# A change to a kernel

A Trainium2 kernel in raw Bass. Each change is traced through the code before it is run; then its result is given, and at the end why.

## The inputs

From the reference program:

~~~python
kernel_name = 'mk_gps_d1_gnn_r8_47cd07'
~~~

The reference program's inputs, by name, type and shape:

~~~text
x: float32 [6250, 256]
src: int32 [106250]
dst: int32 [106250]
edge_attr_256: float32 [106250, 256]
L0_gnn_weights: float32 [512, 256]
L0_gnn_h_bias: float32 [256]
L0_mix_w_qkv: float32 [256, 768]
L0_mix_b_qkv: float32 [768]
L0_mix_kln_g: float32 [32]
L0_mix_kln_b: float32 [32]
L0_mix_vln_g: float32 [32]
L0_mix_vln_b: float32 [32]
L0_mix_w1: float32 [256, 256]
L0_mix_b1: float32 [256]
L0_mix_w2: float32 [256, 256]
L0_mix_b2: float32 [256]
L0_ffn_Wr: float32 [256, 8]
L0_ffn_br: float32 [8]
L0_ffn_W1: float32 [8, 256, 512]
L0_ffn_b1: float32 [8, 512]
L0_ffn_W2: float32 [8, 512, 256]
L0_ffn_b2: float32 [8, 256]
L0_ffn_gamma: float32 [256]
L0_ffn_beta: float32 [256]
~~~

## The kernel

This version passes the check below. Parts that the changes do not touch are left out, as marked.

~~~python
from contextlib import ExitStack
import concourse.bass as bass
from concourse import mybir
ALU = mybir.AluOpType
ACT = mybir.ActivationFunctionType
AX = mybir.AxisListType.X
F32 = mybir.dt.float32
F32R = mybir.dt.float32r
F16 = mybir.dt.float16
I32 = mybir.dt.int32
U32 = mybir.dt.uint32
ds = bass.ds
P = 128
N = 6250
D = 256
E = 106250
KC = D // P
TN = 125
NT = N // TN
CN = 2 * TN
NC = NT // 2
CW = 256
GT = 10
HT = GT // 2
GE = P * GT
NG = -(-E // GE)
LAST = E - GE
W = 128
PASSES = -(-N // W)
NPAD = PASSES * W + W
HEADS = 8
HC = D // HEADS
GR = 2 * HEADS
EX = 8
F = 512
FC = 2 * F // P
EPS = 1e-5
CAPACITY = float(-(-N * 5 // (4 * EX)))
BLK = 10
GAP = 12000
MASKED = 1.0e6
def fin(it, back=0):
    return it + 3 - back
# ... lines 44 to 46 left out
def gps_layer(nc, x, src_l, dst_l, edges, wgnn, hbias, w_qkv, wq_t, b_qkv, bq_l, kln_g, kln_b, vln_g, vln_b,
              w1, b1_l, w2, b2, wr, br, fw1, fb1_l, fw2, fb2, gamma, beta, out):
    ctx = ExitStack()
    with ctx:
        def alloc(stack):
            return lambda name, shape, dt=F32: stack.enter_context(nc.sbuf_tensor(name, shape, dt))
        def sem(name):
            return ctx.enter_context(nc.semaphore(name))
        table = nc.dram_tensor("xn_table", [N, 2 * D], F16, kind="Internal").ap()
        base_d = nc.dram_tensor("base_rows", [N, D], F32, kind="Internal").ap()
        deg_d = nc.dram_tensor("deg_row", [1, N], F32, kind="Internal").ap()
        sb = alloc(ctx)
        ident = sb("ident", [P, P])
        ones = sb("ones", [P, P])
        r1 = sb("r1", [TN, NT])
        nmr1 = sb("nmr1", [TN, NT])
# ... lines 63 to 73 left out
        e32 = sbe("e32", [P, GT, D])
        e_hi = sbe("e_hi", [P, GT, D], F32R)
        e_lo = sbe("e_lo", [P, GT, D], F32R)
        s32 = sbe("s32", [P, GT, W], F32R)
        s16 = sbe("s16", [P, GT, W], F16)
        ones16 = sbe("ones16", [P, 1], F16)
# ... lines 80 to 106 left out
        bm = sbe("bm", [P, KC])
        brows = sbe("brows", [TN, D])
# ... lines 109 to 111 left out
        xch = sbe("xch", [TN, 2, 2, D])
        xnc = sbe("xnc", [TN, 2, D])
        xt_hi = sbe("xt_hi", [P, KC, CW], F32R)
# ... lines 115 to 118 left out
        hm_hi = sbe("hm_hi", [P, KC, CW], F32R)
        hm_lo = sbe("hm_lo", [P, KC, CW], F32R)
# ... lines 121 to 129 left out
        hm = wstage[:, :, D:D + CW]
# ... lines 131 to 184 left out
        bank = [ctx.enter_context(nc.psum_tensor(f"bank{b}", [P, 512], F32)) for b in range(8)]
        ps_seg = [bank[0], bank[1]]
        ps_t, ps_y, ps_deg, ps_xt, ps_kv, ps_acc = bank[2:8]
# ... lines 188 to 200 left out
        s_id, s_const, s_iota, s_mask, s_d, s_dp, s_rel, s_wprep, s_wsplit = (sem(f"s_{n}") for n in (
            "id", "const", "iota", "mask", "d", "dp", "rel", "wprep", "wsplit"))
        s_e = [[sem(f"s_e{u}{h}") for h in range(2)] for u in range(2)]
        s_gat = [[sem(f"s_gat{u}{h}") for h in range(2)] for u in range(2)]
        s_idx, s_carry, s_fl, s_tp, s_flt, s_pj, s_acc, s_dacc = (sem(f"s_{n}") for n in (
            "idx", "carry", "fl", "tp", "flt", "pj", "acc", "dacc"))
        s_hot, s_ehi, s_hot16, s_elo, s_seg = ([sem(f"s_{n}{h}") for h in range(2)] for n in (
            "hot", "ehi", "hot16", "elo", "seg"))
        s_xl = [sem(f"s_xl{u}") for u in range(2)]
        s_xst, s_xt, s_xhi, s_xlo, s_kvp, s_xc, s_sq, s_ve, s_sd, s_kd, s_kvn, s_kva = (
            sem(f"s_{n}") for n in ("xst", "xt", "xhi", "xlo", "kvp", "xc", "sq", "ve", "sd", "kd", "kvn",
                                    "kva"))
        s_c, s_ca, s_cp = (sem(f"s_{n}") for n in ("c", "ca", "cp"))
        s_mxl = [sem(f"s_mxl{u}") for u in range(2)]
        s_mst, s_mt, s_mhi, s_mlo, s_hp, s_hg, s_hhi, s_hlo, s_mp, s_b1, s_bs, s_bd = (
            sem(f"s_{n}") for n in ("mst", "mt", "mhi", "mlo", "hp", "hg", "hhi", "hlo", "mp", "b1", "bs",
                                    "bd"))
        s_pass, s_sums, s_pz, s_br, s_carry_v = (sem(f"s_{n}") for n in ("pass", "sums", "pz", "br", "carry_v"))
        s_dg, s_bl, s_rw, s_hc, s_np, s_na, s_nd, s_y, s_fs, s_fv, s_rst, s_r2, s_mean = (
            sem(f"s_{n}") for n in ("dg", "bl", "rw", "hc", "np", "na", "nd", "y", "fs", "fv", "rst", "r2", "mean"))
# ... lines 221 to 230 left out
        PAIRS_KV, PAIRS_MIX, PAIRS_REST = NT // 2, NC // 2, (NG - NT - 2 * (NC // 2) - 2) // 2
        G_MIX = NT
        G_ODD = G_MIX + 2 * PAIRS_MIX
        G_REST = G_ODD + 2
        def schedule(eng, body, between, last=None):
            with eng.Fori(0, PAIRS_KV) as i:
                for u in range(2):
                    body(i * 2 + u, u, i, kv=i * 2 + u)
            between()
            with eng.Fori(0, PAIRS_MIX) as i:
                for u in range(2):
                    body(i * 2 + (G_MIX + u), u, i + G_MIX // 2, mix=i * 2 + u)
            body(G_ODD, 0, G_ODD // 2, mix=NC - 1)
            body(G_ODD + 1, 1, G_ODD // 2)
            with eng.Fori(0, PAIRS_REST - 1) as i:
                for u in range(2):
                    body(i * 2 + (G_REST + u), u, i + G_REST // 2)
            for u in range(2):
                (last or body)(NG - 2 + u, u, NG // 2 - 1)
        def general(eng, body, start=None, epilogue=None, last=None):
            eng.wait_ge(s_rel, 1)
            ok = eng.value_load(ok_i[0:1, 0:1], min_val=0, max_val=1)
            with eng.If(ok < 1):
                with eng.Fori(1, PASSES) as k:
                    if start is not None:
                        start(k)
                    with eng.Fori(0, NG // 2 - 1) as i:
                        for u in range(2):
                            body(k * NG + (i * 2 + u), u, k * (NG // 2) + i, g=i * 2 + u)
                    for u in range(2):
                        (last or body)(k * NG + (NG - 2 + u), u, k * (NG // 2) + (NG // 2 - 1), g=NG - 2 + u)
                if epilogue is not None:
                    epilogue(NG * PASSES)
            if epilogue is not None:
                with eng.Else():
                    epilogue(NG)
# ... lines 267 to 275 left out
        def _(sp):
# ... lines 277 to 310 left out
            def load_group(it, u, pair, start, kv, mix):
                rows = edges[ds(start, GE), :].rearrange("(p k) d -> p k d", k=GT)
                if kv is not None:
                    xr = x[ds(kv * TN, TN), :]
                if mix is not None:
                    xr = x[ds(mix * CN, CN), :].rearrange("(t p) d -> p t d", p=TN)
                for h in range(2):
                    part = rows[:, h * HT:(h + 1) * HT, :]
                    sp.wait_ge(s_elo[h], fin(it, 1))
                    sp.dma_start(e32[:, h * HT:(h + 1) * HT, :], part).then_inc(s_e[u][h], 16)
                if kv is not None:
                    sp.wait_ge(s_xst, fin(kv, 2))
                    sp.dma_start(xch[:, u, 0, :], xr).then_inc(s_xl[u], 16)
                if mix is not None:
                    sp.wait_ge(s_bs, fin(mix, 2))
                    sp.dma_start(xch[:, u, :, :], xr).then_inc(s_mxl[u], 16)
            def body(it, u, pair, kv=None, mix=None, g=None):
                load_group(it, u, pair, (it if g is None else g) * GE, kv, mix)
            def last(it, u, pair, g=None):
                load_group(it, u, pair, (NG - 2) * GE if u == 0 else LAST, None, None)
            def between():
                sp.wait_ge(s_xst, NT + 2)
            schedule(sp, body, between, last)
            general(sp, body, last=last)
            sp.wait_ge(s_sums, 1)
            sp.dma_start(deg_d, deg_row[0:1, 0:N]).then_inc(s_dg, 16)
            sp.wait_ge(s_dg, 16)
            sp.dma_start(deg_t[:, :], deg_d.rearrange("o (t p) -> (o t) p", p=TN)).then_inc(s_dg, 16)
            sp.wait_ge(s_bd, 16 * (NC + 1))
            for b in range(NT // BLK):
                rows = base_d[b * BLK * TN:(b + 1) * BLK * TN, :].rearrange("(t p) d -> p t d", p=TN)
                for a, z in ((0, 112), (112, TN)):
                    sp.dma_start(x2[a:z, b * BLK:(b + 1) * BLK, :], rows[a:z]).then_inc(s_bl, 16)
            sp.dma_start(wr_sb[:, :, :], wr.rearrange("(c p) e -> p c e", p=P)).then_inc(s_rw, 16)
            sp.dma_start(rt[0:1, 0, :], br.partition_broadcast(1)).then_inc(s_rw, 16)
# ... lines 346 to 368 left out
        def _(pool):
# ... lines 370 to 372 left out
            pool.affine_select(out=ident[:, :], in_=ident[:, :], compare_op=ALU.not_equal, fill=1.0, base=0,
                               pattern=[[-1, P]], channel_multiplier=1).then_inc(s_id, 1)
            pool.memset(ones16[:, :], 1.0).then_inc(s_const, 1)
            pool.memset(half[:, :], -0.5).then_inc(s_const, 1)
            pool.memset(tab_in[:, :], 1.0).then_inc(s_const, 1)
            pool.iota(iota_i[:, :], [[1, W]], base=0, channel_multiplier=0).then_inc(s_iota, 1)
            pool.memset(block_mask[:, :], 0.0).then_inc(s_mask, 1)
            pool.wait_ge(s_mask, 1)
# ... lines 381 to 398 left out
            def zero(b):
                pool.wait_ge(s_lo16, b + 1)
                pool.memset(zero_blk[:, ds(b, 1), :] if not isinstance(b, int) else zero_blk[:, b:b + 1, :],
                            0.0).then_inc(s_zero, 1)
            pool.wait_ge(s_const, 9)
            for b in range(NT // BLK):
                small(b)
                if b:
                    zero(b - 1)
            zero(NT // BLK - 1)
            for b in range(NT // BLK):
                pool.wait_ge(s_tab[b % 2], 32 * (b // 2 + 1))
            def body(it, u, pair, kv=None, mix=None, g=None):
                g = it if g is None else g
                for h in range(2):
                    a = u * GT + h * HT
                    pool.wait_ge(s_seg[h], fin(it, 2))
                    pool.sem_inc(s_carry, 1)
                    pool.tensor_copy(idx[:, a:a + HT], src_sb[:, ds(g * GT + h * HT, HT)]).then_inc(s_idx, 1)
                    pool.wait_ge(s_idx, it * 2 + (h + 1))
                    pool.sem_inc(s_carry, 1)
                    for k in range(a, a + HT):
                        pool.indirect_dma_start(
                            out=gring[:, k, :], out_offset=None, in_=table,
                            in_offset=bass.IndirectOffsetOnAxis(ap=idx[:, k:k + 1], axis=0),
                        ).then_inc(s_gat[u][h], 16)
# ... lines 425 to 468 left out
        def _(act):
            def copy(o, i):
                return nc.scalar.activation(o, i, ACT.Copy)
# ... lines 472 to 474 left out
            act.sem_inc(s_hot16[1], 2)
            act.sem_inc(s_fl, 1)
            act.sem_inc(s_flt, 1)
            act.sem_inc(s_bd, 16)
            for s in (s_xhi, s_sq, s_sd, s_mhi, s_hg, s_hhi):
                act.sem_inc(s, 2)
            for b in range(NT // BLK):
                act.wait_ge(s_r1, b + 1)
# ... lines 483 to 491 left out
            act.wait_ge(s_wprep, 2)
            copy(wkv_hi[:, :, :], wstage[:, :, :]).then_inc(s_wsplit, 1)
            act.wait_ge(s_w2, 16)
            copy(w2_hi[:, :, :], w2_sb).then_inc(s_ca, 1)
            act.wait_ge(s_const, 9)
            nc.scalar.activation(tab_in[:, 1:2], tab_in[:, 0:1], ACT.Sqrt)
            act.wait_ge(s_pz, 2)
            def flush(it, u):
                act.wait_ge(s_seg[1], fin(it, 1))
                act.wait_ge(s_tp, fin(it, 2))
                copy(fl[:, :], ps_seg[1 - u][:, :]).then_inc(s_fl, 1)
            def flush_t(it):
                act.wait_ge(s_tp, fin(it, 1))
                act.wait_ge(s_pj, fin(it, 2))
                copy(fl_t[:, :, :], ps_t[:, :].rearrange("p (c n) -> p c n", c=4)).then_inc(s_flt, 1)
            def epilogue(it):
                flush(it, 0)
                flush_t(it)
            def body(it, u, pair, kv=None, mix=None, g=None):
                flush(it, u)
                for h in range(2):
                    a, z = h * HT, (h + 1) * HT
                    act.wait_ge(s_e[u][h], 16 * (pair + 1))
                    act.wait_ge(s_seg[h], fin(it, 1))
                    copy(e_hi[:, a:z, :], e32[:, a:z, :]).then_inc(s_ehi[h], 1)
                    act.wait_ge(s_hot[h], fin(it))
                    copy(s16[:, a:z, :], s32[:, a:z, :].bitcast(F32)).then_inc(s_hot16[h], 1)
                    if h == 0:
                        if kv is not None:
                            act.wait_ge(s_xt, fin(kv))
                            act.wait_ge(s_kvp, fin(kv, 1))
                            copy(xt_hi[:, :, 0:TN], ps_xt[:, 0:KC * TN].rearrange("p (c n) -> p c n", c=KC)).then_inc(s_xhi, 1)
                        if mix is not None:
                            act.wait_ge(s_mt, fin(mix))
                            act.wait_ge(s_hp, fin(mix, 1))
                            copy(xt_hi[:, :, 0:CN], ps_xt[:, 0:KC * CN].rearrange("p (c n) -> p c n", c=KC)).then_inc(s_mhi, 1)
                        flush_t(it)
                if kv is not None:
                    act.wait_ge(s_xc, fin(kv))
                    act.wait_ge(s_kva, fin(kv))
                    nc.scalar.activation(kvn, xc, ACT.Square).then_inc(s_sq, 1)
                    act.wait_ge(s_ve, fin(kv))
                    nc.scalar.activation(lnst[:, 2, :], lnst[:, 1, :], ACT.Sqrt).then_inc(s_sd, 1)
                if mix is not None:
                    act.wait_ge(s_hp, fin(mix))
                    act.wait_ge(s_hlo, fin(mix, 1))
                    for f in range(KC):
                        g = nc.scalar.activation(hm[:, f, 0:CN], ps_kv[:, f * CW:f * CW + CN], ACT.Gelu, bias=bm[:, f:f + 1])
                    g.then_inc(s_hg, 1)
                    act.wait_ge(s_hg, fin(mix))
                    act.wait_ge(s_mp, fin(mix, 1))
                    copy(hm_hi[:, :, 0:CN], hm[:, :, 0:CN]).then_inc(s_hhi, 1)
                    act.wait_ge(s_bs, fin(mix))
                    act.dma_start(base_d[ds(mix * CN, CN), :].rearrange("(t p) d -> p t d", p=TN), xnc[:, :, :]).then_inc(s_bd, 16)
            def between():
                nc.scalar.activation(tab_in[:, 2:3], tab_in[:, 0:1], ACT.Gelu)
                act.wait_ge(s_c, 3)
                copy(m_hi[:, :, :], p_sb[:, :, :]).then_inc(s_ca, 1)
            schedule(act, body, between)
            general(act, body, epilogue=epilogue)
            act.wait_ge(s_sums, 1)
            act.wait_ge(s_nd, 2)
            nc.scalar.activation(degs[:, 1, :], degs[:, 0, :], ACT.Sqrt).then_inc(s_na, 1)
# ... lines 555 to 618 left out
        def _(pe):
            pe.sem_inc(s_seg[0], 2)
            pe.sem_inc(s_seg[1], 2)
            pe.sem_inc(s_tp, 1)
            pe.sem_inc(s_pj, 1)
            for s in (s_xt, s_kvp, s_kva, s_mt, s_hp, s_mp):
                pe.sem_inc(s, 2)
            pe.wait_ge(s_id, 2)
            pe.wait_ge(s_const, 9)
            pe.wait_ge(s_d, 2)
            pe.transpose(ps_t[0:NG, 0:P], gmin[:, :], ident[:, :]).then_inc(s_dp, 1)
            pe.wait_ge(s_d, 4)
            pe.matmul(ps_y[:, 0:NG], lhsT=bcol_w[:, :], rhs=ident[0:NG, 0:NG], start=True, stop=True).then_inc(s_dp, 1)
            pe.wait_ge(s_d, 8)
            pe.transpose(ps_t[0:1, 0:P], okc[:, 0:1], ident[:, :]).then_inc(s_dp, 1)
# ... lines 634 to 655 left out
            def epilogue(it):
                transposes(it)
                project(it)
            def edge_part(it, u, h):
                pe.wait_ge(s_hot[h], fin(it))
                pe.wait_ge(s_ehi[h], fin(it))
                if h == 0:
                    pe.wait_ge(s_fl, fin(it, 2))
                for k in slots[h]:
                    pe.matmul(ps_seg[u][:, D:2 * D], lhsT=s32[:, k, :], rhs=e_hi[:, k, :], start=k == 0, stop=False, skip_group_check=True)
                pe.wait_ge(s_elo[h], fin(it))
                for k in slots[h]:
                    pe.matmul(ps_seg[u][:, D:2 * D], lhsT=s32[:, k, :], rhs=e_lo[:, k, :], start=False, stop=k == GT - 1, skip_group_check=True)
                pe.wait_ge(s_hot16[h], fin(it))
                if h == 1:
                    pe.wait_ge(s_dacc, fin(it, 1))
                    for k in range(GT):
                        pe.matmul(ps_deg[0:1, 0:W], lhsT=ones16[:, :], rhs=s16[:, k, :], start=k == 0, stop=k == GT - 1)
            def x_part(it, u, pair, h):
                pe.wait_ge(s_gat[u][h], (pair + 1) * (16 * HT))
                for k in slots[h]:
                    for j in range(2):
                        mm = pe.matmul(ps_seg[u][:, 0:D], lhsT=s16[:, k, :], rhs=gring[:, u * GT + k, j * D:(j + 1) * D],
                                       start=False, stop=k == GT - 1 and j == 1, skip_group_check=True)
                mm.then_inc(s_seg[h], 1)
            def accumulate():
                for h in range(KC):
                    mm = pe.matmul(ps_acc[:, h * P:(h + 1) * P], lhsT=kvn[:, D + h * P:D + (h + 1) * P], rhs=kvn[:, h * P:(h + 1) * P],
                                   start=False, stop=True, skip_group_check=True)
                mm.then_inc(s_kva, 1)
            def body(it, u, pair, kv=None, mix=None, g=None):
                edge_part(it, u, 0)
                if kv is not None:
                    pe.wait_ge(s_kvn, fin(kv, 1))
                    accumulate()
                    pe.wait_ge(s_xst, fin(kv))
                    pe.wait_ge(s_xlo, fin(kv, 1))
                    for c in range(KC):
                        mm = pe.transpose(ps_xt[:, c * TN:(c + 1) * TN], xnc[:, 0, c * P:(c + 1) * P], ident[0:TN, 0:TN])
                    mm.then_inc(s_xt, 1)
                if mix is not None:
                    pe.wait_ge(s_mst, mix * 2 + 2)
                    pe.wait_ge(s_mlo, fin(mix, 1))
                    for j in range(2):
                        for c in range(KC):
                            mm = pe.transpose(ps_xt[:, c * CN + j * TN:c * CN + (j + 1) * TN], xnc[:, j, c * P:(c + 1) * P], ident[0:TN, 0:TN])
                    mm.then_inc(s_mt, 1)
                x_part(it, u, pair, 0)
                transposes(it)
                if kv is not None:
# ... lines 706 to 709 left out
                    for n, (a, b) in enumerate(ops):
                        mm = pe.matmul(ps_kv[0:TN, :], lhsT=a, rhs=b, start=n == 0, stop=n == len(ops) - 1)
                    mm.then_inc(s_kvp, 1)
                if mix is not None:
                    pe.wait_ge(s_mhi, fin(mix))
                    pe.wait_ge(s_mlo, fin(mix))
                    pe.wait_ge(s_hg, fin(mix, 1))
                    for f in range(KC):
                        ops = [(a[:, c, f * P:(f + 1) * P], b[:, c, :]) for c in range(KC) for a, b in products((m_hi, xt_hi), (m_lo, xt_lo))]
# ... lines 719 to 733 left out
            def between():
                pe.wait_ge(s_kvn, NT + 2)
                accumulate()
                pe.wait_ge(s_c, 1)
                for h in range(KC):
                    mm = pe.matmul(ps_kv[:, h * D:(h + 1) * D], lhsT=kv_t[:, h, :], rhs=w1_sb[:, h, :], start=True, stop=True)
                mm.then_inc(s_cp, 1)
                pe.wait_ge(s_c, 2)
                pe.wait_ge(s_xlo, NT + 2)
                for o in range(KC):
                    for c in range(KC):
                        pe.matmul(ps_xt[:, o * D:(o + 1) * D], lhsT=wq_sb[:, c, o * P:(o + 1) * P], rhs=p_sb[:, c, :], start=c == 0, stop=c == KC - 1)
                for f in range(KC):
                    for c in range(KC):
                        mm = pe.matmul(ps_acc[:, f:f + 1], lhsT=p_sb[:, c, f * P:(f + 1) * P], rhs=bq[:, c:c + 1], start=c == 0, stop=c == KC - 1)
                mm.then_inc(s_cp, 1)
                pe.wait_ge(s_c, 6)
                pe.wait_ge(s_ca, 2)
# ... lines 752 to 839 left out
            chunks(pe, step)
        @block.vector
        def _(v):
            for s in (s_hot[0], s_hot[1], s_elo[0], s_elo[1], s_xst, s_xlo, s_xc, s_ve, s_kvn, s_mlo, s_hlo, s_bs):
                v.sem_inc(s, 2)
            v.sem_inc(s_acc, 1)
            v.sem_inc(s_dacc, 1)
# ... lines 847 to 924 left out
            v.wait_ge(s_zero, 1 + NT // BLK)
            def one_hot(it, g, h):
                a, z = h * HT, (h + 1) * HT
                v.wait_ge(s_seg[h], fin(it, 1))
                v.tensor_tensor(s32[:, a:z, :], iota[:, :].unsqueeze(1).broadcast_to([P, HT, W]),
                                rel[:, ds(g * GT + a, HT)].unsqueeze(2).broadcast_to([P, HT, W]), ALU.is_equal).then_inc(s_hot[h], 1)
            def low_edges(it, h):
                a, z = h * HT, (h + 1) * HT
                v.wait_ge(s_ehi[h], fin(it))
                v.tensor_tensor(e_lo[:, a:z, :], e32[:, a:z, :], e_hi[:, a:z, :].bitcast(F32), ALU.subtract).then_inc(s_elo[h], 1)
            def degrees(it, g):
                b = v.value_load(brow[0:1, ds(g, 1)], min_val=0, max_val=NPAD - W)
                v.wait_ge(s_seg[1], fin(it, 1))
                v.wait_ge(s_dacc, fin(it, 2))
                v.tensor_tensor(deg_row[0:1, ds(b, W)], deg_row[0:1, ds(b, W)], ps_deg[0:1, 0:W], ALU.add).then_inc(s_dacc, 1)
                return b
            def flush(it, b):
                v.wait_ge(s_pj, fin(it, 1))
                v.wait_ge(s_acc, fin(it, 2))
                v.tensor_tensor(acc_y[:, :, ds(b, W)], acc_y[:, :, ds(b, W)], ps_y[:, 0:KC * W].rearrange("p (c n) -> p c n", c=KC),
                                ALU.add).then_inc(s_acc, 1)
            def body(it, u, pair, kv=None, mix=None, g=None):
                g = it if g is None else g
                one_hot(it, g, 0)
                if kv is not None:
                    v.wait_ge(s_xl[u], 16 * (pair + 1))
                    v.wait_ge(s_xt, fin(kv, 1))
                    v.tensor_scalar(xnc[:, 0, :], xch[:, u, 0, :], r1[:, ds(kv, 1)], nmr1[:, ds(kv, 1)], ALU.mult, ALU.add).then_inc(s_xst, 1)
                if mix is not None:
                    v.wait_ge(s_mxl[u], 16 * (pair + (1 - G_MIX // 2)))
                    v.wait_ge(s_bd, mix * 16 + 16)
                    for j in range(2):
                        v.tensor_scalar(xnc[:, j, :], xch[:, u, j, :], r1[:, ds(mix * 2 + j, 1)], nmr1[:, ds(mix * 2 + j, 1)],
                                        ALU.mult, ALU.add).then_inc(s_mst, 1)
                low_edges(it, 0)
                if kv is not None:
                    v.wait_ge(s_xhi, fin(kv))
                    v.tensor_tensor(xt_lo[:, :, 0:TN], ps_xt[:, 0:KC * TN].rearrange("p (c n) -> p c n", c=KC),
                                    xt_hi[:, :, 0:TN].bitcast(F32), ALU.subtract).then_inc(s_xlo, 1)
                if mix is not None:
                    v.wait_ge(s_mhi, fin(mix))
                    v.tensor_tensor(xt_lo[:, :, 0:CN], ps_xt[:, 0:KC * CN].rearrange("p (c n) -> p c n", c=KC),
                                    xt_hi[:, :, 0:CN].bitcast(F32), ALU.subtract).then_inc(s_mlo, 1)
                one_hot(it, g, 1)
                b = degrees(it, g)
                low_edges(it, 1)
                if kv is not None:
                    v.wait_ge(s_kvp, fin(kv))
                    v.wait_ge(s_sq, fin(kv, 1))
                    v.tensor_tensor(xc, ps_kv[0:TN, :], bkv[:, :], ALU.add).then_inc(s_xc, 1)
                flush(it, b)
                if kv is not None:
                    kvg = kvn.rearrange("p (g e) -> p g e", e=HC)
                    kvh = kvn.rearrange("p (s h e) -> p s h e", s=2, e=HC)
                    v.wait_ge(s_sq, fin(kv))
                    v.tensor_reduce(lnst[:, 0, :], kvg, AX, ALU.add).then_inc(s_kd, 1)
                    v.wait_ge(s_kd, kv * 4 + 1)
                    v.tensor_scalar(lnst[:, 1, :], lnst[:, 0, :], 1.0 / HC, EPS, ALU.mult, ALU.add).then_inc(s_ve, 1)
                    v.wait_ge(s_sd, fin(kv))
                    v.reciprocal(lnst[:, 3, :], lnst[:, 2, :]).then_inc(s_kd, 1)
                    v.wait_ge(s_kd, kv * 4 + 2)
                    v.tensor_tensor(kvg, xc.rearrange("p (g e) -> p g e", e=HC), wide(lnst[:, 3, :], GR, HC), ALU.mult).then_inc(s_kd, 1)
                    v.wait_ge(s_kd, kv * 4 + 3)
                    v.tensor_tensor(kvh, kvh, lns[:, 0:2, :].unsqueeze(2).broadcast_to([TN, 2, HEADS, HC]), ALU.mult).then_inc(s_kd, 1)
                    v.wait_ge(s_kd, kv * 4 + 4)
                    v.tensor_tensor(kvh, kvh, lns[:, 2:4, :].unsqueeze(2).broadcast_to([TN, 2, HEADS, HC]), ALU.add).then_inc(s_kvn, 1)
                if mix is not None:
                    v.wait_ge(s_hhi, fin(mix))
                    v.tensor_tensor(hm_lo[:, :, 0:CN], hm[:, :, 0:CN], hm_hi[:, :, 0:CN].bitcast(F32), ALU.subtract).then_inc(s_hlo, 1)
                    v.tensor_tensor(xnc[:, :, :], xnc[:, :, :], xch[:, u, :, :], ALU.add).then_inc(s_b1, 1)
                    v.wait_ge(s_b1, mix * 2 + 1)
                    v.tensor_tensor(xnc[:, :, :], xnc[:, :, :], brows[:, :].unsqueeze(1).broadcast_to([TN, 2, D]), ALU.add).then_inc(s_b1, 1)
                    v.wait_ge(s_b1, mix * 2 + 2)
                    v.wait_ge(s_mp, fin(mix))
                    v.tensor_tensor(xnc[:, :, :], xnc[:, :, :], ps_acc[0:TN, :].rearrange("p (t d) -> p t d", t=2), ALU.add).then_inc(s_bs, 1)
            def between():
                v.wait_ge(s_kva, NT + 3)
                v.wait_ge(s_mask, 1 + P // HC)
                v.tensor_tensor(kv_t[:, :, :], ps_acc[:, 0:KC * P].rearrange("p (c n) -> p c n", c=KC),
                                block_mask[:, :].unsqueeze(1).broadcast_to([P, KC, P]), ALU.mult).then_inc(s_c, 1)
                v.wait_ge(s_cp, 1)
                v.tensor_copy(p_sb[:, :, :], ps_kv[:, :].rearrange("p (c n) -> p c n", c=KC)).then_inc(s_c, 1)
                v.wait_ge(s_cp, 2)
                v.tensor_tensor(p_sb[:, :, :], ps_xt[:, :].rearrange("p (c n) -> p c n", c=KC), w1_sb[:, :, :], ALU.add).then_inc(s_c, 1)
                v.tensor_tensor(bm[:, :], ps_acc[:, 0:KC], b1c[:, :], ALU.add).then_inc(s_c, 1)
                v.wait_ge(s_ca, 2)
                v.wait_ge(s_c, 3)
                v.tensor_tensor(m_lo[:, :, :], p_sb[:, :, :], m_hi[:, :, :].bitcast(F32), ALU.subtract).then_inc(s_c, 1)
                v.tensor_tensor(w2_lo[:, :, :], w2_sb, w2_hi[:, :, :].bitcast(F32), ALU.subtract).then_inc(s_c, 1)
# ... lines 1014 to 1019 left out
                v.tensor_scalar(brow[0:1, 1:NG + 1], brow[0:1, 1:NG + 1], W, None, ALU.add).then_inc(s_pass, 1)
                v.wait_ge(s_pass, k * 3)
                v.sem_inc(s_carry_v, 1)
            def epilogue(it):
                flush(it, degrees(it, NG))
                v.wait_ge(s_dacc, fin(it, 1))
                v.wait_ge(s_acc, fin(it, 1))
                v.sem_inc(s_sums, 1)
            schedule(v, body, between)
            general(v, body, start, epilogue)
            v.sem_inc(s_fx[0], 2)
            v.sem_inc(s_fx[1], 2)
# ... lines 1032 to 1181 left out
_ARGS = (("x", "x"), ("src_l", None), ("dst_l", None), ("edges", "edge_attr_256"), ("wgnn", "L0_gnn_weights"),
# ... lines 1183 to 1187 left out
def kernel(**inputs):
# ... lines 1189 to 1205 left out
    for name, source in _ARGS:
        a = np.ascontiguousarray(laid[name] if source is None else np.asarray(inputs[source]))
        arrays[name] = a
        args.append(nc.dram_tensor(name, a.shape, mybir.dt.from_np(a.dtype), kind="ExternalInput").ap())
    out = nc.dram_tensor("out", (N, D), F32, kind="ExternalOutput").ap()
# ... lines 1211 to 1214 left out
~~~

## The check

Each version is built for the chip and then run in the instruction-level simulator with its race detector on. The run must end, and the outputs must be finite and agree with the reference within bounds. A version can fail by a data race, a semaphore race, a deadlock, NaN or inf, wrong values, a read of memory that it has not written, or a refusal by the build. The simulator fills memory that was never written with NaN and refuses most reads of bytes that still belong to an earlier tile.

## Change 1, to the kernel above

~~~diff
--- before.py
+++ after.py
@@ -53,7 +53,7 @@
         def sem(name):
             return ctx.enter_context(nc.semaphore(name))
         table = nc.dram_tensor("xn_table", [N, 2 * D], F16, kind="Internal").ap()
-        base_d = nc.dram_tensor("base_rows", [N, D], F32, kind="Internal").ap()
+        base_d = nc.dram_tensor("base_rows", [CN + N, D], F32, kind="Internal").ap()
         deg_d = nc.dram_tensor("deg_row", [1, N], F32, kind="Internal").ap()
         sb = alloc(ctx)
         ident = sb("ident", [P, P])
@@ -204,17 +204,16 @@
         s_gat = [[sem(f"s_gat{u}{h}") for h in range(2)] for u in range(2)]
         s_idx, s_carry, s_fl, s_tp, s_flt, s_pj, s_acc, s_dacc = (sem(f"s_{n}") for n in (
             "idx", "carry", "fl", "tp", "flt", "pj", "acc", "dacc"))
-        s_hot, s_ehi, s_hot16, s_elo, s_seg = ([sem(f"s_{n}{h}") for h in range(2)] for n in (
-            "hot", "ehi", "hot16", "elo", "seg"))
+        s_hot, s_ehi, s_hot16, s_elo, s_edge, s_seg = ([sem(f"s_{n}{h}") for h in range(2)] for n in (
+            "hot", "ehi", "hot16", "elo", "edge", "seg"))
         s_xl = [sem(f"s_xl{u}") for u in range(2)]
         s_xst, s_xt, s_xhi, s_xlo, s_kvp, s_xc, s_sq, s_ve, s_sd, s_kd, s_kvn, s_kva = (
             sem(f"s_{n}") for n in ("xst", "xt", "xhi", "xlo", "kvp", "xc", "sq", "ve", "sd", "kd", "kvn",
                                     "kva"))
         s_c, s_ca, s_cp = (sem(f"s_{n}") for n in ("c", "ca", "cp"))
-        s_mxl = [sem(f"s_mxl{u}") for u in range(2)]
-        s_mst, s_mt, s_mhi, s_mlo, s_hp, s_hg, s_hhi, s_hlo, s_mp, s_b1, s_bs, s_bd = (
-            sem(f"s_{n}") for n in ("mst", "mt", "mhi", "mlo", "hp", "hg", "hhi", "hlo", "mp", "b1", "bs",
-                                    "bd"))
+        s_mxl, s_bd = ([sem(f"s_{n}{u}") for u in range(2)] for n in ("mxl", "bd"))
+        s_mst, s_hp, s_hg, s_hhi, s_hlo, s_mp, s_b1, s_bs = (
+            sem(f"s_{n}") for n in ("mst", "hp", "hg", "hhi", "hlo", "mp", "b1", "bs"))
         s_pass, s_sums, s_pz, s_br, s_carry_v = (sem(f"s_{n}") for n in ("pass", "sums", "pz", "br", "carry_v"))
         s_dg, s_bl, s_rw, s_hc, s_np, s_na, s_nd, s_y, s_fs, s_fv, s_rst, s_r2, s_mean = (
             sem(f"s_{n}") for n in ("dg", "bl", "rw", "hc", "np", "na", "nd", "y", "fs", "fv", "rst", "r2", "mean"))
@@ -241,12 +240,12 @@
                 for u in range(2):
                     body(i * 2 + (G_MIX + u), u, i + G_MIX // 2, mix=i * 2 + u)
             body(G_ODD, 0, G_ODD // 2, mix=NC - 1)
-            body(G_ODD + 1, 1, G_ODD // 2)
+            body(G_ODD + 1, 1, G_ODD // 2, put=NC - 1)
             with eng.Fori(0, PAIRS_REST - 1) as i:
                 for u in range(2):
                     body(i * 2 + (G_REST + u), u, i + G_REST // 2)
             for u in range(2):
-                (last or body)(NG - 2 + u, u, NG // 2 - 1)
+                (last or body)(NG - 2 + u, u, NG // 2 - 1, ahead=u == 0)
         def general(eng, body, start=None, epilogue=None, last=None):
             eng.wait_ge(s_rel, 1)
             ok = eng.value_load(ok_i[0:1, 0:1], min_val=0, max_val=1)
@@ -258,7 +257,7 @@
                         for u in range(2):
                             body(k * NG + (i * 2 + u), u, k * (NG // 2) + i, g=i * 2 + u)
                     for u in range(2):
-                        (last or body)(k * NG + (NG - 2 + u), u, k * (NG // 2) + (NG // 2 - 1), g=NG - 2 + u)
+                        (last or body)(k * NG + (NG - 2 + u), u, k * (NG // 2) + (NG // 2 - 1), g=NG - 2 + u, ahead=u == 0)
                 if epilogue is not None:
                     epilogue(NG * PASSES)
             if epilogue is not None:
@@ -322,11 +321,11 @@
                     sp.wait_ge(s_xst, fin(kv, 2))
                     sp.dma_start(xch[:, u, 0, :], xr).then_inc(s_xl[u], 16)
                 if mix is not None:
-                    sp.wait_ge(s_bs, fin(mix, 2))
+                    sp.wait_ge(s_bd[u], (pair + (1 - G_MIX // 2)) * 16)
                     sp.dma_start(xch[:, u, :, :], xr).then_inc(s_mxl[u], 16)
-            def body(it, u, pair, kv=None, mix=None, g=None):
+            def body(it, u, pair, kv=None, mix=None, g=None, ahead=True, put=None):
                 load_group(it, u, pair, (it if g is None else g) * GE, kv, mix)
-            def last(it, u, pair, g=None):
+            def last(it, u, pair, g=None, ahead=True):
                 load_group(it, u, pair, (NG - 2) * GE if u == 0 else LAST, None, None)
             def between():
                 sp.wait_ge(s_xst, NT + 2)
@@ -336,9 +335,10 @@
             sp.dma_start(deg_d, deg_row[0:1, 0:N]).then_inc(s_dg, 16)
             sp.wait_ge(s_dg, 16)
             sp.dma_start(deg_t[:, :], deg_d.rearrange("o (t p) -> (o t) p", p=TN)).then_inc(s_dg, 16)
-            sp.wait_ge(s_bd, 16 * (NC + 1))
+            sp.wait_ge(s_bd[0], 16 * (NC - NC // 2 + 1))
+            sp.wait_ge(s_bd[1], 16 * (NC // 2 + 1))
             for b in range(NT // BLK):
-                rows = base_d[b * BLK * TN:(b + 1) * BLK * TN, :].rearrange("(t p) d -> p t d", p=TN)
+                rows = base_d[CN + b * BLK * TN:CN + (b + 1) * BLK * TN, :].rearrange("(t p) d -> p t d", p=TN)
                 for a, z in ((0, 112), (112, TN)):
                     sp.dma_start(x2[a:z, b * BLK:(b + 1) * BLK, :], rows[a:z]).then_inc(s_bl, 16)
             sp.dma_start(wr_sb[:, :, :], wr.rearrange("(c p) e -> p c e", p=P)).then_inc(s_rw, 16)
@@ -374,6 +374,7 @@
                                pattern=[[-1, P]], channel_multiplier=1).then_inc(s_id, 1)
             pool.memset(ones16[:, :], 1.0).then_inc(s_const, 1)
             pool.memset(half[:, :], -0.5).then_inc(s_const, 1)
+            pool.memset(xch[:, 1, 1, :], 0.0).then_inc(s_const, 1)
             pool.memset(tab_in[:, :], 1.0).then_inc(s_const, 1)
             pool.iota(iota_i[:, :], [[1, W]], base=0, channel_multiplier=0).then_inc(s_iota, 1)
             pool.memset(block_mask[:, :], 0.0).then_inc(s_mask, 1)
@@ -400,7 +401,7 @@
                 pool.wait_ge(s_lo16, b + 1)
                 pool.memset(zero_blk[:, ds(b, 1), :] if not isinstance(b, int) else zero_blk[:, b:b + 1, :],
                             0.0).then_inc(s_zero, 1)
-            pool.wait_ge(s_const, 9)
+            pool.wait_ge(s_const, 10)
             for b in range(NT // BLK):
                 small(b)
                 if b:
@@ -408,7 +409,7 @@
             zero(NT // BLK - 1)
             for b in range(NT // BLK):
                 pool.wait_ge(s_tab[b % 2], 32 * (b // 2 + 1))
-            def body(it, u, pair, kv=None, mix=None, g=None):
+            def body(it, u, pair, kv=None, mix=None, g=None, ahead=True, put=None):
                 g = it if g is None else g
                 for h in range(2):
                     a = u * GT + h * HT
@@ -475,8 +476,8 @@
             act.sem_inc(s_hot16[1], 2)
             act.sem_inc(s_fl, 1)
             act.sem_inc(s_flt, 1)
-            act.sem_inc(s_bd, 16)
-            for s in (s_xhi, s_sq, s_sd, s_mhi, s_hg, s_hhi):
+            act.sem_inc(s_bd[0], 16)
+            for s in (s_xst, s_xhi, s_sq, s_sd, s_hg, s_hhi):
                 act.sem_inc(s, 2)
             for b in range(NT // BLK):
                 act.wait_ge(s_r1, b + 1)
@@ -493,7 +494,7 @@
             copy(wkv_hi[:, :, :], wstage[:, :, :]).then_inc(s_wsplit, 1)
             act.wait_ge(s_w2, 16)
             copy(w2_hi[:, :, :], w2_sb).then_inc(s_ca, 1)
-            act.wait_ge(s_const, 9)
+            act.wait_ge(s_const, 10)
             nc.scalar.activation(tab_in[:, 1:2], tab_in[:, 0:1], ACT.Sqrt)
             act.wait_ge(s_pz, 2)
             def flush(it, u):
@@ -507,48 +508,72 @@
             def epilogue(it):
                 flush(it, 0)
                 flush_t(it)
-            def body(it, u, pair, kv=None, mix=None, g=None):
+            def prepare(it, u, pair, h):
+                act.wait_ge(s_e[u][h], 16 * (pair + 1))
+                act.wait_ge(s_edge[h], fin(it, 1))
+                copy(e_hi[:, h * HT:(h + 1) * HT, :], e32[:, h * HT:(h + 1) * HT, :]).then_inc(s_ehi[h], 1)
+            def prepare16(it, h):
+                act.wait_ge(s_hot[h], fin(it))
+                act.wait_ge(s_seg[h], fin(it, 1))
+                act.wait_ge(s_edge[1], fin(it, 1))
+                copy(s16[:, h * HT:(h + 1) * HT, :], s32[:, h * HT:(h + 1) * HT, :].bitcast(F32)).then_inc(s_hot16[h], 1)
+            def first_half(it, pair):
+                prepare(it, 0, pair, 0)
+                prepare16(it, 0)
+            def body(it, u, pair, kv=None, mix=None, g=None, ahead=True, put=None):
+                if kv is not None:
+                    act.wait_ge(s_xl[u], 16 * (pair + 1))
+                    act.wait_ge(s_xt, fin(kv, 1))
+                    nc.scalar.activation(xnc[:, 0, :], xch[:, u, 0, :], ACT.Identity, bias=nmr1[:, ds(kv, 1)],
+                                         scale=r1[:, ds(kv, 1)]).then_inc(s_xst, 1)
+                if mix is not None:
+                    act.wait_ge(s_mxl[u], 16 * (pair + (1 - G_MIX // 2)))
+                    act.wait_ge(s_bs, fin(mix, 1))
+                    for j in range(2):
+                        nc.scalar.activation(xnc[:, j, :], xch[:, u, j, :], ACT.Identity, bias=nmr1[:, ds(mix * 2 + j, 1)],
+                                             scale=r1[:, ds(mix * 2 + j, 1)]).then_inc(s_mst, 1)
+                    put = mix - 1
+                if put is not None:
+                    act.dma_start(base_d[ds(put * CN + CN, CN), :].rearrange("(t p) d -> p t d", p=TN),
+                                  xch[:, 1 - u, :, :]).then_inc(s_bd[1 - u], 16)
                 flush(it, u)
-                for h in range(2):
-                    a, z = h * HT, (h + 1) * HT
-                    act.wait_ge(s_e[u][h], 16 * (pair + 1))
-                    act.wait_ge(s_seg[h], fin(it, 1))
-                    copy(e_hi[:, a:z, :], e32[:, a:z, :]).then_inc(s_ehi[h], 1)
-                    act.wait_ge(s_hot[h], fin(it))
-                    copy(s16[:, a:z, :], s32[:, a:z, :].bitcast(F32)).then_inc(s_hot16[h], 1)
-                    if h == 0:
-                        if kv is not None:
-                            act.wait_ge(s_xt, fin(kv))
-                            act.wait_ge(s_kvp, fin(kv, 1))
-                            copy(xt_hi[:, :, 0:TN], ps_xt[:, 0:KC * TN].rearrange("p (c n) -> p c n", c=KC)).then_inc(s_xhi, 1)
-                        if mix is not None:
-                            act.wait_ge(s_mt, fin(mix))
-                            act.wait_ge(s_hp, fin(mix, 1))
-                            copy(xt_hi[:, :, 0:CN], ps_xt[:, 0:KC * CN].rearrange("p (c n) -> p c n", c=KC)).then_inc(s_mhi, 1)
-                        flush_t(it)
+                prepare(it, u, pair, 1)
+                prepare16(it, 1)
+                if kv is not None:
+                    act.wait_ge(s_xt, fin(kv))
+                    act.wait_ge(s_kvp, fin(kv, 1))
+                    copy(xt_hi[:, :, 0:TN], ps_xt[:, 0:KC * TN].rearrange("p (c n) -> p c n", c=KC)).then_inc(s_xhi, 1)
+                if mix is not None:
+                    act.wait_ge(s_xt, fin(mix + NT))
+                    act.wait_ge(s_hp, fin(mix, 1))
+                    copy(xt_hi[:, :, 0:CN], ps_xt[:, 0:KC * CN].rearrange("p (c n) -> p c n", c=KC)).then_inc(s_xhi, 1)
+                flush_t(it)
+                if mix is not None:
+                    act.wait_ge(s_hp, fin(mix))
+                    act.wait_ge(s_hlo, fin(mix, 1))
+                    for f in range(KC):
+                        gelu = nc.scalar.activation(hm[:, f, 0:CN], ps_kv[:, f * CW:f * CW + CN], ACT.Gelu, bias=bm[:, f:f + 1])
+                    gelu.then_inc(s_hg, 1)
+                    act.wait_ge(s_hg, fin(mix))
+                    act.wait_ge(s_mp, fin(mix, 1))
+                    copy(hm_hi[:, :, 0:CN], hm[:, :, 0:CN]).then_inc(s_hhi, 1)
+                if ahead:
+                    prepare(it + 1, 1 - u, pair + u, 0)
                 if kv is not None:
                     act.wait_ge(s_xc, fin(kv))
                     act.wait_ge(s_kva, fin(kv))
                     nc.scalar.activation(kvn, xc, ACT.Square).then_inc(s_sq, 1)
                     act.wait_ge(s_ve, fin(kv))
                     nc.scalar.activation(lnst[:, 2, :], lnst[:, 1, :], ACT.Sqrt).then_inc(s_sd, 1)
-                if mix is not None:
-                    act.wait_ge(s_hp, fin(mix))
-                    act.wait_ge(s_hlo, fin(mix, 1))
-                    for f in range(KC):
-                        g = nc.scalar.activation(hm[:, f, 0:CN], ps_kv[:, f * CW:f * CW + CN], ACT.Gelu, bias=bm[:, f:f + 1])
-                    g.then_inc(s_hg, 1)
-                    act.wait_ge(s_hg, fin(mix))
-                    act.wait_ge(s_mp, fin(mix, 1))
-                    copy(hm_hi[:, :, 0:CN], hm[:, :, 0:CN]).then_inc(s_hhi, 1)
-                    act.wait_ge(s_bs, fin(mix))
-                    act.dma_start(base_d[ds(mix * CN, CN), :].rearrange("(t p) d -> p t d", p=TN), xnc[:, :, :]).then_inc(s_bd, 16)
+                if ahead:
+                    prepare16(it + 1, 0)
             def between():
                 nc.scalar.activation(tab_in[:, 2:3], tab_in[:, 0:1], ACT.Gelu)
                 act.wait_ge(s_c, 3)
                 copy(m_hi[:, :, :], p_sb[:, :, :]).then_inc(s_ca, 1)
+            first_half(0, 0)
             schedule(act, body, between)
-            general(act, body, epilogue=epilogue)
+            general(act, body, lambda k: first_half(k * NG, k * (NG // 2)), epilogue)
             act.wait_ge(s_sums, 1)
             act.wait_ge(s_nd, 2)
             nc.scalar.activation(degs[:, 1, :], degs[:, 0, :], ACT.Sqrt).then_inc(s_na, 1)
@@ -619,12 +644,14 @@
         def _(pe):
             pe.sem_inc(s_seg[0], 2)
             pe.sem_inc(s_seg[1], 2)
+            pe.sem_inc(s_edge[0], 2)
+            pe.sem_inc(s_edge[1], 2)
             pe.sem_inc(s_tp, 1)
             pe.sem_inc(s_pj, 1)
-            for s in (s_xt, s_kvp, s_kva, s_mt, s_hp, s_mp):
+            for s in (s_xt, s_kvp, s_kva, s_hp, s_mp):
                 pe.sem_inc(s, 2)
             pe.wait_ge(s_id, 2)
-            pe.wait_ge(s_const, 9)
+            pe.wait_ge(s_const, 10)
             pe.wait_ge(s_d, 2)
             pe.transpose(ps_t[0:NG, 0:P], gmin[:, :], ident[:, :]).then_inc(s_dp, 1)
             pe.wait_ge(s_d, 4)
@@ -659,19 +686,22 @@
             def edge_part(it, u, h):
                 pe.wait_ge(s_hot[h], fin(it))
                 pe.wait_ge(s_ehi[h], fin(it))
+                if h == 1:
+                    pe.wait_ge(s_hot16[0], fin(it))
+                    pe.wait_ge(s_hot16[1], fin(it))
+                    pe.wait_ge(s_dacc, fin(it, 1))
+                    for k in range(GT):
+                        pe.matmul(ps_deg[0:1, 0:W], lhsT=ones16[:, :], rhs=s16[:, k, :], start=k == 0, stop=k == GT - 1)
                 if h == 0:
                     pe.wait_ge(s_fl, fin(it, 2))
                 for k in slots[h]:
                     pe.matmul(ps_seg[u][:, D:2 * D], lhsT=s32[:, k, :], rhs=e_hi[:, k, :], start=k == 0, stop=False, skip_group_check=True)
                 pe.wait_ge(s_elo[h], fin(it))
                 for k in slots[h]:
-                    pe.matmul(ps_seg[u][:, D:2 * D], lhsT=s32[:, k, :], rhs=e_lo[:, k, :], start=False, stop=k == GT - 1, skip_group_check=True)
+                    mm = pe.matmul(ps_seg[u][:, D:2 * D], lhsT=s32[:, k, :], rhs=e_lo[:, k, :], start=False, stop=k == GT - 1, skip_group_check=True)
+                mm.then_inc(s_edge[h], 1)
+            def x_part(it, u, pair, h):
                 pe.wait_ge(s_hot16[h], fin(it))
-                if h == 1:
-                    pe.wait_ge(s_dacc, fin(it, 1))
-                    for k in range(GT):
-                        pe.matmul(ps_deg[0:1, 0:W], lhsT=ones16[:, :], rhs=s16[:, k, :], start=k == 0, stop=k == GT - 1)
-            def x_part(it, u, pair, h):
                 pe.wait_ge(s_gat[u][h], (pair + 1) * (16 * HT))
                 for k in slots[h]:
                     for j in range(2):
@@ -683,7 +713,7 @@
                     mm = pe.matmul(ps_acc[:, h * P:(h + 1) * P], lhsT=kvn[:, D + h * P:D + (h + 1) * P], rhs=kvn[:, h * P:(h + 1) * P],
                                    start=False, stop=True, skip_group_check=True)
                 mm.then_inc(s_kva, 1)
-            def body(it, u, pair, kv=None, mix=None, g=None):
+            def body(it, u, pair, kv=None, mix=None, g=None, ahead=True, put=None):
                 edge_part(it, u, 0)
                 if kv is not None:
                     pe.wait_ge(s_kvn, fin(kv, 1))
@@ -695,11 +725,11 @@
                     mm.then_inc(s_xt, 1)
                 if mix is not None:
                     pe.wait_ge(s_mst, mix * 2 + 2)
-                    pe.wait_ge(s_mlo, fin(mix, 1))
+                    pe.wait_ge(s_xlo, fin(mix + NT, 1))
                     for j in range(2):
                         for c in range(KC):
                             mm = pe.transpose(ps_xt[:, c * CN + j * TN:c * CN + (j + 1) * TN], xnc[:, j, c * P:(c + 1) * P], ident[0:TN, 0:TN])
-                    mm.then_inc(s_mt, 1)
+                    mm.then_inc(s_xt, 1)
                 x_part(it, u, pair, 0)
                 transposes(it)
                 if kv is not None:
@@ -711,8 +741,8 @@
                         mm = pe.matmul(ps_kv[0:TN, :], lhsT=a, rhs=b, start=n == 0, stop=n == len(ops) - 1)
                     mm.then_inc(s_kvp, 1)
                 if mix is not None:
-                    pe.wait_ge(s_mhi, fin(mix))
-                    pe.wait_ge(s_mlo, fin(mix))
+                    pe.wait_ge(s_xhi, fin(mix + NT))
+                    pe.wait_ge(s_xlo, fin(mix + NT))
                     pe.wait_ge(s_hg, fin(mix, 1))
                     for f in range(KC):
                         ops = [(a[:, c, f * P:(f + 1) * P], b[:, c, :]) for c in range(KC) for a, b in products((m_hi, xt_hi), (m_lo, xt_lo))]
@@ -840,7 +870,7 @@
             chunks(pe, step)
         @block.vector
         def _(v):
-            for s in (s_hot[0], s_hot[1], s_elo[0], s_elo[1], s_xst, s_xlo, s_xc, s_ve, s_kvn, s_mlo, s_hlo, s_bs):
+            for s in (s_hot[0], s_hot[1], s_elo[0], s_elo[1], s_xlo, s_xc, s_ve, s_kvn, s_hlo, s_bs):
                 v.sem_inc(s, 2)
             v.sem_inc(s_acc, 1)
             v.sem_inc(s_dacc, 1)
@@ -925,7 +955,8 @@
             v.wait_ge(s_zero, 1 + NT // BLK)
             def one_hot(it, g, h):
                 a, z = h * HT, (h + 1) * HT
-                v.wait_ge(s_seg[h], fin(it, 1))
+                v.wait_ge(s_edge[h], fin(it, 1))
+                v.wait_ge(s_hot16[h], fin(it, 1))
                 v.tensor_tensor(s32[:, a:z, :], iota[:, :].unsqueeze(1).broadcast_to([P, HT, W]),
                                 rel[:, ds(g * GT + a, HT)].unsqueeze(2).broadcast_to([P, HT, W]), ALU.is_equal).then_inc(s_hot[h], 1)
             def low_edges(it, h):
@@ -943,35 +974,30 @@
                 v.wait_ge(s_acc, fin(it, 2))
                 v.tensor_tensor(acc_y[:, :, ds(b, W)], acc_y[:, :, ds(b, W)], ps_y[:, 0:KC * W].rearrange("p (c n) -> p c n", c=KC),
                                 ALU.add).then_inc(s_acc, 1)
-            def body(it, u, pair, kv=None, mix=None, g=None):
+            def body(it, u, pair, kv=None, mix=None, g=None, ahead=True, put=None):
                 g = it if g is None else g
-                one_hot(it, g, 0)
-                if kv is not None:
-                    v.wait_ge(s_xl[u], 16 * (pair + 1))
-                    v.wait_ge(s_xt, fin(kv, 1))
-                    v.tensor_scalar(xnc[:, 0, :], xch[:, u, 0, :], r1[:, ds(kv, 1)], nmr1[:, ds(kv, 1)], ALU.mult, ALU.add).then_inc(s_xst, 1)
-                if mix is not None:
-                    v.wait_ge(s_mxl[u], 16 * (pair + (1 - G_MIX // 2)))
-                    v.wait_ge(s_bd, mix * 16 + 16)
-                    for j in range(2):
-                        v.tensor_scalar(xnc[:, j, :], xch[:, u, j, :], r1[:, ds(mix * 2 + j, 1)], nmr1[:, ds(mix * 2 + j, 1)],
-                                        ALU.mult, ALU.add).then_inc(s_mst, 1)
-                low_edges(it, 0)
+                one_hot(it, g, 1)
+                low_edges(it, 1)
+                b = degrees(it, g)
                 if kv is not None:
                     v.wait_ge(s_xhi, fin(kv))
                     v.tensor_tensor(xt_lo[:, :, 0:TN], ps_xt[:, 0:KC * TN].rearrange("p (c n) -> p c n", c=KC),
                                     xt_hi[:, :, 0:TN].bitcast(F32), ALU.subtract).then_inc(s_xlo, 1)
                 if mix is not None:
-                    v.wait_ge(s_mhi, fin(mix))
+                    v.wait_ge(s_xhi, fin(mix + NT))
                     v.tensor_tensor(xt_lo[:, :, 0:CN], ps_xt[:, 0:KC * CN].rearrange("p (c n) -> p c n", c=KC),
-                                    xt_hi[:, :, 0:CN].bitcast(F32), ALU.subtract).then_inc(s_mlo, 1)
-                one_hot(it, g, 1)
-                b = degrees(it, g)
-                low_edges(it, 1)
+                                    xt_hi[:, :, 0:CN].bitcast(F32), ALU.subtract).then_inc(s_xlo, 1)
+                if ahead:
+                    one_hot(it + 1, g + 1, 0)
                 if kv is not None:
                     v.wait_ge(s_kvp, fin(kv))
                     v.wait_ge(s_sq, fin(kv, 1))
                     v.tensor_tensor(xc, ps_kv[0:TN, :], bkv[:, :], ALU.add).then_inc(s_xc, 1)
+                if mix is not None:
+                    v.wait_ge(s_hhi, fin(mix))
+                    v.tensor_tensor(hm_lo[:, :, 0:CN], hm[:, :, 0:CN], hm_hi[:, :, 0:CN].bitcast(F32), ALU.subtract).then_inc(s_hlo, 1)
+                if ahead:
+                    low_edges(it + 1, 0)
                 flush(it, b)
                 if kv is not None:
                     kvg = kvn.rearrange("p (g e) -> p g e", e=HC)
@@ -989,14 +1015,13 @@
                     v.wait_ge(s_kd, kv * 4 + 4)
                     v.tensor_tensor(kvh, kvh, lns[:, 2:4, :].unsqueeze(2).broadcast_to([TN, 2, HEADS, HC]), ALU.add).then_inc(s_kvn, 1)
                 if mix is not None:
-                    v.wait_ge(s_hhi, fin(mix))
-                    v.tensor_tensor(hm_lo[:, :, 0:CN], hm[:, :, 0:CN], hm_hi[:, :, 0:CN].bitcast(F32), ALU.subtract).then_inc(s_hlo, 1)
-                    v.tensor_tensor(xnc[:, :, :], xnc[:, :, :], xch[:, u, :, :], ALU.add).then_inc(s_b1, 1)
+                    v.wait_ge(s_mst, mix * 2 + 2)
+                    v.tensor_tensor(xch[:, u, :, :], xnc[:, :, :], xch[:, u, :, :], ALU.add).then_inc(s_b1, 1)
                     v.wait_ge(s_b1, mix * 2 + 1)
-                    v.tensor_tensor(xnc[:, :, :], xnc[:, :, :], brows[:, :].unsqueeze(1).broadcast_to([TN, 2, D]), ALU.add).then_inc(s_b1, 1)
+                    v.tensor_tensor(xch[:, u, :, :], xch[:, u, :, :], brows[:, :].unsqueeze(1).broadcast_to([TN, 2, D]), ALU.add).then_inc(s_b1, 1)
                     v.wait_ge(s_b1, mix * 2 + 2)
                     v.wait_ge(s_mp, fin(mix))
-                    v.tensor_tensor(xnc[:, :, :], xnc[:, :, :], ps_acc[0:TN, :].rearrange("p (t d) -> p t d", t=2), ALU.add).then_inc(s_bs, 1)
+                    v.tensor_tensor(xch[:, u, :, :], xch[:, u, :, :], ps_acc[0:TN, :].rearrange("p (t d) -> p t d", t=2), ALU.add).then_inc(s_bs, 1)
             def between():
                 v.wait_ge(s_kva, NT + 3)
                 v.wait_ge(s_mask, 1 + P // HC)
@@ -1020,11 +1045,16 @@
                 v.tensor_scalar(brow[0:1, 1:NG + 1], brow[0:1, 1:NG + 1], W, None, ALU.add).then_inc(s_pass, 1)
                 v.wait_ge(s_pass, k * 3)
                 v.sem_inc(s_carry_v, 1)
+                first_half(k * NG)
+            def first_half(it):
+                one_hot(it, 0, 0)
+                low_edges(it, 0)
             def epilogue(it):
                 flush(it, degrees(it, NG))
                 v.wait_ge(s_dacc, fin(it, 1))
                 v.wait_ge(s_acc, fin(it, 1))
                 v.sem_inc(s_sums, 1)
+            first_half(0)
             schedule(v, body, between)
             general(v, body, start, epilogue)
             v.sem_inc(s_fx[0], 2)
~~~

### Trace

1. The hunks in order.
- `base_d` grows by CN = 250 rows.
- New semaphores are `s_edge[h]` and a split `s_bd[u]`. `s_mt`, `s_mhi` and `s_mlo` go, and their uses move to `s_xt`, `s_xhi` and `s_xlo` at offset NT.
- `schedule` and `general` gain `ahead`, and group G_ODD+1 gains `put=NC - 1`.
- SP's mix load waits on `s_bd[u]`, its final waits are split, and `base_d` reads shift by CN.
- Pool clears `xch[:, 1, 1, :]`, and the printed `s_const` waits become 10.
- ACT takes over the normalisation into `xnc`, stores `xch` a chunk late, and prepares half 0 of the next group early.
- PE moves the degree matmuls ahead of the half-1 edge matmuls, increments `s_edge`, and moves the `s_hot16` wait.
- DVE drops the normalisation, runs half 0 one group ahead, and writes residuals into `xch[:, u]` instead of `xnc`.

2. Constants. N = 6250, TN = 125, NT = 50, CN = 250, NC = 25, GE = 1280, NG = 84. PAIRS_KV = 25, PAIRS_MIX = 12, G_MIX = 50, G_ODD = 74, G_REST = 76. `fin(it)` is it+3 and `fin(it, 1)` is it+2, so a semaphore primed with 2 stands at it+2 once group it-1 has finished.

3. `s_bd` counts. ACT primes only `s_bd[0]` with 16.
- mix 0 (u=0, pair 25): SP waits for `s_bd[0]` at 16, met by the prime. ACT sets put = -1, writes rows 0..249 from `xch[:, 1]`, and adds 16 to `s_bd[1]`.
- mix 1 (u=1, pair 25): SP waits for `s_bd[1]` at 16, which is that dummy store.
- mix 2 (pair 26): SP waits for `s_bd[0]` at 32, the prime plus put 0, which ACT issues in mix 1.
- mix 24 (pair 37): SP waits for 13*16, the prime plus puts 0, 2, ..., 22.
- The end waits are 14*16 on `s_bd[0]` and 13*16 on `s_bd[1]`. Put 24 completes the first, and puts -1, 1, ..., 23 complete the second.
Every count agrees, and each wait needs every earlier increment of its semaphore.

4. Does the dummy store read unwritten bytes? `xch[:, 1, 0]` holds the kv 49 load, for which ACT waited on `s_xl[1]`. `xch[:, 1, 1]` is cleared by `pool.memset(xch[:, 1, 1, :], 0.0).then_inc(s_const, 1)`, and ACT passes `act.wait_ge(s_const, 10)`. Rows 0..249 are never read back, since SP starts at CN. Other `s_const` increments are in lines left out, so the total of 10 rests on the previous 9 plus one.

5. Merged counters. `s_xt` reaches 2+50 after the kv part, and mix m makes it m+53, which is `fin(mix + NT)`. `s_xhi` and `s_xlo` give the same sum. PE's `s_xlo, fin(mix + NT, 1)` at mix 0 is 52, the state after kv 49. `s_xst` is now both primed and incremented on ACT, and SP's `NT + 2` still holds.

6. Half 0 ahead. ACT at (it, u) prepares (it+1, 1-u, pair+u): u=0 gives the same pair with u=1, and u=1 gives the next pair with u=0. The first trip comes from `first_half(0, 0)` on ACT and `first_half(0)` on DVE. The last group has `ahead` False.
Is `s32` half 0 overwritten too early? `one_hot(it+1, g+1, 0)` waits for `s_edge[0]` at fin(it) and `s_hot16[0]` at fin(it), covering the fp32 matmuls and the fp16 copy. `s16` half 0 waits for `s_seg[0]` and for `s_edge[1]`, which follows the degree matmuls in PE order. `e_hi` waits for `s_edge[h]`. These reads are protected.

7. Does the look-ahead form a cycle? SP loads e32 half 0 of it+1 after `s_elo[0]` at fin(it), which DVE produced during body it-1. ACT's `prepare(it+1, ..., 0)` waits for that load and for PE's `s_edge[0]` of it, which PE reaches at the start of its body. DVE's `low_edges(it + 1, 0)` waits for ACT's `s_ehi[0]`, issued before ACT waits on `s_xc`. In a mix body, `s_hhi` is issued before that prepare and DVE computes `hm_lo` before its `low_edges`, so the orders match. No cycle appears in the printed lines; part of PE's mix body is left out.

8. `xnc` in the mix part. ACT's write for mix m waits for `s_bs` at m+2, after the residual of m-1, which read `xnc` and waited for `s_mp`. For mix 0, ACT passed `act.wait_ge(s_xt, fin(kv))` for kv 49, so the last transpose of `xnc` has finished. DVE's read waits for `s_mst` at mix*2+2. The Identity activation takes [125, 1] scale and bias operands, which the Trainium skill (ScalarE page) permits.

9. Is each late store ordered after the three DVE writes of the `xch` slot it reads? In a mix body ACT runs `act.wait_ge(s_bs, fin(mix, 1))` before `put = mix - 1`. At mix 1 this is 3: the prime of 2 plus the residual of mix 0. At mix 24 it is 26, which covers mix 23. Stores -1 to 23 are therefore ordered.

10. Store 24 comes from `body(G_ODD + 1, 1, G_ODD // 2, put=NC - 1)`, that is it = 75, u = 1, mix None. The `s_bs` wait sits inside `if mix is not None:` and is skipped. The first ACT instruction of that body is `act.dma_start(base_d[ds(put * CN + CN, CN), :]..., xch[:, 1 - u, :, :])`, reading `xch[:, 0]`. The residual of mix 24 is complete only when `s_bs` reaches 27.

11. Could an earlier ACT wait imply `s_bs` = 27? The last ones in body 74 are `prepare(75, 1, 37, 0)` and `prepare16(75, 0)`.
- They wait for `s_e[1][0]`, `s_edge[0]`, `s_hot[0]` at fin(75), `s_seg[0]` at fin(74) and `s_edge[1]` at fin(74).
- DVE issues `one_hot(75, 75, 0)`, which feeds `s_hot[0]`, before `hm_lo`, `low_edges(75, 0)`, `flush` and the three adds into `xch[:, 0]`.
- `s_edge[1]` of 74 needs `s_elo[1]` of 74, which DVE produces near the start of its body.
- `s_e[1][0]` needs `s_elo[0]` of 74, from DVE's body 73.
- ACT's `s_mp` wait is fin(24, 1), the previous chunk.
None follows the final add. That add itself waits for `s_mp` at fin(24), from PE's second mix product, which needs ACT's `s_hhi` and DVE's `s_hlo`. A left-out PE wait on `s_bs` at 27 before an increment ACT consumes here could not be met, if the `s_mp` matmuls come later in PE's stream; if they come earlier, the printed waits still show no such edge.

12. Consequence. DVE's writes `v.tensor_tensor(xch[:, u, :, :], ...)` at mix 24, u = 0, and the DMA read of the same bytes by store 24 have no edge between them. The engines synchronise only through semaphores, as the Trainium skill's architecture page states. The store may carry rows without the MLP output or bias, and the detector sees an unordered write and read whatever the timing. SP's later `s_bd[0]` wait only shows that the store finished.

13. Remaining places. `ps_deg` is rewritten only after `s_dacc` at fin(it, 1), DVE's read of the previous sums. `ps_xt` is re-transposed only after `s_xlo`. `hm` is rewritten only after `s_hlo` of the previous chunk. No earlier fault was found.

14. The fault met first is the unwaited final store of `xch[:, 0]`, and it does not depend on the schedule. Wrong values in the last 250 rows could follow, but the detector would report the access pair first. The forecast is a data race.

Verdict before the run: it fails with a data race (chance of passing: 5 in 100).

### Result

The version failed with a data race.

~~~text
RaceCondition: Single-core race (core 0)
READ(xch) without proper synchronization with prior op WRITE(xch) which is DVE instruction #1112, but this READ is only synchronized with DVE instructions through #1108. The current op is SDMA packets on HWDGE queue of Activation (qActDynamicHW) engines 0,1,2,3,4 (#25 on engine 0).
Prior Instruction I-5271 : DVE TensorTensor wait:S[s_mst]>=50 out=[dt.float32@xch_set:[[1024, 125], [1, 512]]] in=[dt.float32@xnc_set:[[512, 125], [1, 512]], dt.float32@xch_set:[[1024, 125], [1, 512]]] op=AluOpType.add  update:S[s_b1]++1
Current Instruction I-1511 : ACT DMACopy out=[dt.float32@base_rows_set+1600000:[[256, 125], [32000, 2], [1, 256]]] in=[dt.float32@xch_set:[[1024, 125], [256, 2], [1, 256]]] queue=qActDynamicHW mode=Copy oob_is_err=True cce_op=AluOpType.bypass single_packet=False ant_dge_precooked=True  update:S[s_bd0]+=16
~~~

## Trying a fix

Step 10 found it. Offset 1600000 is row 6250, the start of store 24; `s_mst` at 50 marks mix 24's first residual add, DVE #1112, while ACT is ordered only through #1108. The store needs `s_bs` at 27, `fin(put)`, directly before it, covering all three adds.

~~~diff
--- before.py
+++ after.py
@@ -534,4 +534,6 @@
                                              scale=r1[:, ds(mix * 2 + j, 1)]).then_inc(s_mst, 1)
                     put = mix - 1
+                elif put is not None:
+                    act.wait_ge(s_bs, fin(put))
                 if put is not None:
                     act.dma_start(base_d[ds(put * CN + CN, CN), :].rearrange("(t p) d -> p t d", p=TN),
~~~

With put = 24 the wait is for 27, which only the third add of mix 24 supplies, so the store follows all three. ACT has by then issued `s_hhi` and the early half 0 that DVE consumes, and each mix body already starts with the same kind of wait, so a new deadlock is unlikely. The remaining risk is a second fault in groups 76 to 83, the general branch or the left-out tail, which the first run never reached. Chance of passing: 88 in 100.

The patched version passed the check.

The run confirms that a wait for 27 before store 24 removes the race, without deadlock, on the drawn inputs; the patched version was not run on a chip. The patch cures the fault. Because the wait is in ACT's own stream, it orders more than the store: in body 75, ACT's `flush(it, u)` and what follows now also wait behind the residual of mix 24. The printed lines do not show which branch of `general` ran.

## Why change 1 failed

The deciding rule, from the Trainium skill's architecture page, is that engines synchronise only through semaphores, so a delayed store needs a wait, direct or through other waits, that is met only after its last producer has finished. The old kernel had `act.wait_ge(s_bs, fin(mix))` just before its store of `xnc`. `s_bs` rises on the third add, which waits for the earlier two through `s_b1`.

A chip has no such order either, so the last 250 rows could be stored before their adds finish (not run).

The trace in hindsight. The forecast was right, and by the real cause. Steps 10 and 11 decided it, and they hold. The recounts agree: 14*16 and 13*16 for `s_bd`, 26 for `s_bs` at mix 24.

Step 4 rested on left-out `s_const` increments, and steps 7 and 11 on left-out PE lines. The message settles step 11: no hidden edge covers the adds. The patched version, which differs only by the added wait, shows that the total of 10 is reached and that the look-ahead did not deadlock in the run. The trace named no second fault, and the run showed none.

To carry over. When a store is delayed into the next loop body, check the peeled body that issues the final store: a wait placed under the loop body's condition may not run there, so look for a wait on the last producer's count, or for a chain of waits that follows that producer.
